# A change to a kernel

A Trainium2 kernel in raw Bass. Each change is traced through the code before it is run; then its result is given, and at the end why.

## The inputs

The reference program's inputs, by name, type and shape:

~~~text
x: float32 [4, 512, 256]
cond_2048: float32 [4, 512]
mask_BxSx1_fk1: float32 [4, 512, 1]
mask_BxS_ff1: float32 [4, 512]
L0_cond_ln_w: float32 [256]
L0_cond_ln_b: float32 [256]
L0_cond_Wq: float32 [256, 256]
L0_cond_bq: float32 [256]
L0_cond_Wk: float32 [256, 256]
L0_cond_bk: float32 [256]
L0_cond_Wv: float32 [256, 256]
L0_cond_bv: float32 [256]
L0_cond_W_emb: float32 [512, 512]
L0_cond_b_emb: float32 [512]
L0_cond_ln2_w: float32 [256]
L0_cond_ln2_b: float32 [256]
L0_cond_W_out: float32 [256, 256]
L0_cond_b_out: float32 [256]
L1_cond_norm_w: float32 [256]
L1_cond_norm_b: float32 [256]
L1_cond_q_w: float32 [256, 256]
L1_cond_q_b: float32 [256]
L1_cond_k_w: float32 [256, 256]
L1_cond_k_b: float32 [256]
L1_cond_v_w: float32 [256, 256]
L1_cond_v_b: float32 [256]
L1_cond_emb_w: float32 [512, 512]
L1_cond_emb_b: float32 [512]
L1_cond_sb_norm_w: float32 [256]
L1_cond_sb_norm_b: float32 [256]
L1_cond_out_w: float32 [256, 256]
L1_cond_out_b: float32 [256]
~~~

## The kernel

This version passes the check below. Parts that the changes do not touch are left out, as marked.

~~~python
from contextlib import ExitStack
import numpy as np
import concourse.bass as bass
from concourse import mybir
P = 128
B, T, D, TE = 4, 512, 256, 512
NT = T // P
KT = D // P
H0, DH0 = 8, 32
H1, DH1 = 16, 16
G, HG = 4, 4
EPS = 1e-5
MASKED = 1.0e6
N_COLS = 46
SPLIT = 6 * DH1
R_MASK = SPLIT
R_MAX = R_MASK + 3
K_MAX = R_MAX
K_EXP = R_MAX + 2
PROBS = 2
PLACES_Q = (slice(0, 3), slice(3, 5), slice(5, 6))
PLACES_K = (slice(1, 6, 2), slice(2, 5, 2), slice(0, 1))
F32 = mybir.dt.float32
BF16 = mybir.dt.bfloat16
ALU = mybir.AluOpType
ACT = mybir.ActivationFunctionType
AX = mybir.AxisListType
class Signal:
    def __init__(self, sem, per_batch):
        self.sem, self.per_batch = sem, per_batch
    def at(self, b, k):
        return b * self.per_batch + k
class Chain:
    def __init__(self, engine, steps, b):
        self.engine, self.steps, self.b, self.k = engine, steps, b, 0
# ... lines 36 to 39 left out
def build(nc, a, out):
    with ExitStack() as ctx:
        def sb(name, shape, dt=F32):
            return ctx.enter_context(nc.sbuf_tensor(name, shape, dt))
        def sem(name):
            return ctx.enter_context(nc.semaphore(name))
        def counted(name, per_batch):
            return Signal(sem(name), per_batch)
        consts = sb("consts", [P, 2 * P + B + 2])
        ident = consts[:, 0:P]
# ... lines 50 to 81 left out
        minus_half = sb("minus_half", [P, NT])
        eps_col = sb("eps_col", [P, NT])
        x = sb("x", [P, B, NT, D])
        xn = [sb("xn_in", [P, NT, D]), sb("xn_mid", [P, NT, D])]
        xn_t = sb("xn_t", [P, KT, T])
        stats = [sb(f"stats{i}", [P, NT, 6]) for i in range(2)]
        mean_var = [sb(f"mean_var{i}", [P, NT, 2]) for i in range(2)]
        var_eps = [sb(f"var_eps{i}", [P, NT]) for i in range(2)]
        rstd = [sb(f"rstd{i}", [P, NT]) for i in range(2)]
        spare = sb("spare", [P, 8])
        film_now = sb("film_now", [P, 2 * KT])
        mask_now = sb("mask_now", [P, NT])
        half_h = sb("half_h", [P, KT, T])
# ... lines 95 to 109 left out
        v1 = sb("v1", [P, NT, H1, 32])
# ... lines 111 to 118 left out
        qv = in_probs(0, 4).rearrange("p (n d) -> p n d", d=2 * D)
        k_exp = in_probs(4, KT).rearrange("p (f t) -> p f t", t=T)
        q_exp = in_probs(6, 2).rearrange("p (n d) -> p n d", d=D)
        q_t = sb("q_t", [P, KT, T])
        k_tok = sb("k_tok", [P, NT, D])
        mask0_wide = sb("mask0_wide", [P, T])
        att = sb("att", [P, KT, P])
# ... lines 126 to 128 left out
        q_max = sb("q_max", [P, NT, H0])
        q_sum = sb("q_sum", [P, NT * H0])
        q_rec = sb("q_rec", [P, NT * H0])
        ps = ctx.enter_context(nc.psum_tensor("ps", [P, 8, 512], F32))
        scratch = nc.dram_tensor("scratch", (KT, 2, SPLIT, P // DH1, T), BF16, kind="Internal").ap()
        mask1_scratch = nc.dram_tensor("mask1_scratch", (B, 3, T), BF16, kind="Internal").ap()
        SCORES = 0
        MAXIMA = 3
        OUTPUT = 5
        TURNED = 6
        SIDE = 7
# ... lines 140 to 144 left out
        s_v1_clear, s_bias1_read = sem("s_v1_clear"), sem("s_bias1_read")
# ... lines 146 to 148 left out
        rstd_ready = [counted(f"rstd_ready{i}", 1) for i in range(4)]
        xn_ready = [counted(f"xn_ready{i}", NT) for i in range(4)]
# ... lines 151 to 157 left out
        x_ready = [counted(f"x_ready{i}", 2) for i in range(2)]
# ... lines 159 to 161 left out
        qv_read = counted("qv_read", NT)
        k_max_ready = counted("k_max_ready", KT)
        k_exp_ready = counted("k_exp_ready", KT)
        q_cent_ready = counted("q_cent_ready", 1)
        q_exp_ready = counted("q_exp_ready", 1)
        v0_ready = counted("v0_ready", 1)
        k_tok_ps = counted("k_tok_ps", 1)
        k_tok_ready = counted("k_tok_ready", 1)
        q_t_ps = counted("q_t_ps", 1)
        q_t_ready = counted("q_t_ready", 1)
# ... lines 172 to 196 left out
        o_tp_ps = counted("o_tp_ps", G)
        y1_done = counted("y1_done", G)
        stored = counted("stored", 16)
        a_done = counted("a_done", 1)
        dve_a = counted("dve_a", 9)
        dve_b = counted("dve_b", 2)
        dve_pre = counted("dve_pre", 1)
        dve_att = counted("dve_att", 2 * G)
        norm_y = counted("norm_y", G)
        dve_post = counted("dve_post", 2)
        mask_now_ready = counted("mask_now_ready", 1)
        pool_norm = [counted(f"pool_norm{i}", 1) for i in range(4)]
        SETUP_POOL = 4
        STEPS = G * NT
        XN_PRE, QK_AT, XN_POST, OUT_AT, V_AT = (1, 2), ((3, 4), (7, 8)), (5, 6), (9, 10), (11, 12)
        SECOND_PART = (6, 10)
        block = ctx.enter_context(nc.Block())
        rows = lambda v: v.rearrange("(c p) n -> p c n", p=P)
        tokens_of = lambda b: x[:, bass.ds(b, 1), :, :].rearrange("p a n d -> p (a n) d")
        def first(b):
            return isinstance(b, int) and b == 0
        TURN_AT, ATT_AT, Y_AT, APPLY_AT, XN_AT, SILU_AT, LAST_AT = 0, 2, 4, 4, 6, 7, 9
        def layer0(engine, stage_a, both):
            stage_a(0)
            with engine.Fori(0, B - 1) as b:
                both(b)
# ... lines 223 to 231 left out
        def layer1(engine, turn, last_b):
            turn(0, None, None, last_b)
            turn(1, 0, None)
            with engine.Fori(1, B - 1) as b:
                turn(b + 1, b, b - 1)
            turn(None, B - 1, B - 2)
            turn(None, None, B - 1)
        @block.sync
        def _(sp):
            def load(name, dst, src):
                sp.dma_start(dst, src).then_inc(loaded[name], 16)
# ... lines 243 to 332 left out
        def _(pool):
            k0 = [0]
            def link(instruction):
                k0[0] += 1
                instruction.then_inc(s_setup_pool, 1)
                pool.wait_ge(s_setup_pool, k0[0])
            link(nc.gpsimd.memset(minus_half[:, :], -0.5))
            link(nc.gpsimd.memset(eps_col[:, :], EPS))
            def clear():
                link(nc.gpsimd.memset(q_stack[SPLIT:P, :, :], 1.0))
                link(nc.gpsimd.memset(k_stack[SPLIT:P, :, :], 1.0))
                assert k0[0] == SETUP_POOL
                pool.wait_ge(loaded["masks"], 2 * 16)
                link(nc.gpsimd.tensor_scalar(mask1_rest[:, 0, :], mask1_rows, 1.0, MASKED, ALU.subtract, ALU.mult))
                link(nc.gpsimd.tensor_copy(mask1_part[:, 0, :], mask1_rest[:, 0, :]))
                link(nc.gpsimd.tensor_tensor(mask1_rest[:, 1, :], mask1_rest[:, 0, :], mask1_part[:, 0, :], ALU.subtract))
                link(nc.gpsimd.tensor_copy(mask1_part[:, 1, :], mask1_rest[:, 1, :]))
                link(nc.gpsimd.tensor_tensor(mask1_rest[:, 2, :], mask1_rest[:, 1, :], mask1_part[:, 1, :], ALU.subtract))
                nc.gpsimd.tensor_copy(mask1_part[:, 2, :], mask1_rest[:, 2, :]).then_inc(s_mask_parts, 1)
            def norm(i, b):
                m = i % 2
                pool.wait_ge(stats_ready[i].sem, stats_ready[i].at(b, 1))
                nc.gpsimd.tensor_tensor(var_eps[m][:, :], mean_var[m][:, :, 1], eps_col[:, :], ALU.add).then_inc(pool_norm[i].sem, 1)
                pool.wait_ge(pool_norm[i].sem, pool_norm[i].at(b, 1))
                nc.gpsimd.tensor_tensor(rstd[m][:, :], var_eps[m][:, :], minus_half[:, :], ALU.pow).then_inc(rstd_ready[i].sem, 1)
            def plus_bias(layer, b):
                pool.wait_ge(xn_ready[2 * layer].sem, xn_ready[2 * layer].at(b, NT))
                nc.gpsimd.tensor_tensor(spare[:, 4:5], eps_col[:, 0:1], eps_col[:, 0:1], ALU.add)
                nc.gpsimd.tensor_tensor(tokens_of(b), tokens_of(b), bias_out[:, layer:layer + 1, :].to_broadcast([P, NT, D]),
                                        ALU.add).then_inc(plus_ready[layer].sem, 1)
            def stage_a(b):
                norm(0, b)
                pool.wait_ge(loaded["vectors"], 16)
                plus_bias(0, b)
                pool.wait_ge(plus_ready[0].sem, plus_ready[0].at(b, 1))
                clear()
                pool.wait_ge(loaded["x_rest"], 16)
            def both(b):
                norm(0, b + 1)
                plus_bias(0, b + 1)
                norm(1, b)
            layer0(pool, stage_a, both)
            def split(b, f):
                pool.wait_ge(part0_ready.sem, part0_ready.at(b, f + 1))
                nc.gpsimd.tensor_tensor(qk_rest[:, f, :, :], qk[:, f, :, :], qk_part[:, 0, f, :, :], ALU.subtract
                                        ).then_inc(rest_ready.sem, 1)
                pool.wait_ge(part1_ready.sem, part1_ready.at(b, f + 1))
                nc.gpsimd.tensor_tensor(qk_part[:, 2, f, :, :], qk_rest[:, f, :, :], qk_part[:, 1, f, :, :], ALU.subtract
                                        ).then_inc(part2_ready.sem, 1)
            def last_b(s):
                if s == Y_AT:
                    norm(1, B - 1)
            def turn(pre, att_b, post, beside=lambda s: None):
                if pre is not None:
                    norm(2, pre)
                for s in range(STEPS):
                    beside(s)
                if pre is not None:
                    plus_bias(1, pre)
                if post is not None:
                    norm(3, post)
                if pre is not None:
                    split(pre, 0)
                    split(pre, 1)
            layer1(pool, turn, last_b)
        @block.scalar
        def _(act):
            act.wait_ge(loaded["cols"], 16)
            nc.scalar.activation(cond_tanh[:, :, :], cond, ACT.Tanh, scale=0.5).then_inc(s_tanh_c, 1)
            def take_xn_t(layer, b, f, bank):
                act.wait_ge(tp_ready[2 * layer].sem, tp_ready[2 * layer].at(b, f + 1))
                nc.scalar.copy(xn_t[:, f, :], ps[:, bank, :]).then_inc(xnt_ready[layer].sem, 1)
            def modulate(layer, b, f, bank):
                act.wait_ge(tp_ready[2 * layer + 1].sem, tp_ready[2 * layer + 1].at(b, f + 1))
                nc.scalar.activation(half_h[:, f, :], ps[:, bank, :], ACT.Identity, bias=film_now[:, KT + f:KT + f + 1],
                                     scale=film_now[:, f:f + 1]).then_inc(half_ready[layer].sem, 1)
            def tanh(layer, b):
                act.wait_ge(half_ready[layer].sem, half_ready[layer].at(b, KT))
                nc.scalar.activation(tanh_h[:, :, :], half_h[:, :, :], ACT.Tanh).then_inc(tanh_ready[layer].sem, 1)
            def a_exp_k(b):
                for f in range(KT):
                    act.wait_ge(k_max_ready.sem, k_max_ready.at(b, f + 1))
                    nc.scalar.activation(k_exp[:, f, :], k_exp[:, f, :], ACT.Exp, bias=k_negmax[:, f:f + 1],
                                         accum_out=k_sum[:, f:f + 1]).then_inc(k_exp_ready.sem, 1)
            def a_exp_q(b):
                act.wait_ge(q_cent_ready.sem, q_cent_ready.at(b, 1))
                nc.scalar.activation(q_exp, qv[:, :, 0:D], ACT.Exp).then_inc(q_exp_ready.sem, 1)
            def b_take(b, bank):
                act.wait_ge(k_tok_ps.sem, k_tok_ps.at(b, 1))
                nc.scalar.copy(k_tok[:, :, :], ps[:, bank:bank + 2, :]).then_inc(k_tok_ready.sem, 1)
                act.wait_ge(q_t_ps.sem, q_t_ps.at(b, 1))
                nc.scalar.copy(q_t[:, :, :], ps[:, bank + 2:bank + 4, :]).then_inc(q_t_ready.sem, 1)
            def take_xn(b):
                for f in range(KT):
                    take_xn_t(0, b, f, f)
            def modulated(b, bank):
                for f in range(KT):
                    modulate(0, b, f, bank + f)
                tanh(0, b)
            def stage_a(b):
                take_xn(b)
                a_exp_k(b)
                for i in range(2):
                    act.wait_ge(s_part_ps, i + 1)
                    nc.scalar.copy(cond_part[:, i, :], ps[:, 6 + i, :]).then_inc(s_part, 1)
                act.wait_ge(s_part_ps, 3)
                nc.scalar.copy(bias_part, ps[:, 5, 0:D]).then_inc(s_part, 1)
                a_exp_q(b)
            def both(b):
                b_take(b, 4)
                take_xn(b + 1)
                a_exp_k(b + 1)
                modulated(b, 4)
                a_exp_q(b + 1)
            layer0(act, stage_a, both)
            def last_b(s):
                if s == TURN_AT:
                    b_take(B - 1, 0)
                if s == XN_AT:
                    modulated(B - 1, 0)
            def take_qk(b, f, side):
                act.wait_ge(qk_ps.sem, qk_ps.at(b, 2 * f + side + 1))
                nc.scalar.activation(qk[:, f, side, :], ps[:, SIDE, :], ACT.Identity, bias=bias_col[:, 1 + side, f:f + 1]
                                     ).then_inc(qk_ready.sem, 1)
# ... lines 457 to 509 left out
        def _(dve):
            k0 = [0]
            def link(instruction):
                k0[0] += 1
                instruction.then_inc(s_setup_dve, 1)
                dve.wait_ge(s_setup_dve, k0[0])
            def weights0():
                dve.wait_ge(loaded["cols"], 16)
                nc.vector.tensor_copy(ln_b_wide[:, :, :, :], ln_b[:, :, :].unsqueeze(3).to_broadcast([P, 2, KT, P])
                                      ).then_inc(s_wide, 1)
                dve.wait_ge(s_tanh_c, 1)
                link(nc.vector.memset(cond_t[:, :, :], 0.0))
                now = cond_t[:, :, 0:B]
                link(nc.vector.scalar_tensor_tensor(now, cond_tanh[:, :, :], 1.0, cond, ALU.add, ALU.mult))
                nc.vector.tensor_scalar(now, now, 0.5, None, ALU.mult).then_inc(s_cond_t, 1)
# ... lines 525 to 529 left out
            def biases0():
                dve.wait_ge(s_bias0_ps, 1)
                gains(0, (w_k0, w_qv0)).then_inc(s_weights0, 1)
                nc.vector.tensor_tensor(bias_col[:, 0, :], ps[:, 4, 0:KT], bias_col_in[:, 0, :], ALU.add)
                dve.wait_ge(loaded["vectors"], 16)
                link(nc.vector.tensor_tensor(bias_qv0[:, :], ps[:, 5, :], bias_qv0_in, ALU.add))
            def rest_of_setup():
                dve.wait_ge(loaded["ident"], 16)
                nc.vector.tensor_copy(ident_bf[:, :], ident).then_inc(s_ident_bf, 1)
                dve.wait_ge(s_bias1_ps, 1)
                nc.vector.tensor_tensor(bias_col[:, 1:3, :], ps[:, 4, 32:32 + 2 * KT].rearrange("p (i f) -> p i f", f=KT),
                                        bias_col_in[:, 1:3, :], ALU.add)
                nc.vector.tensor_tensor(bias_v1[:, :], ps[:, 5, D:2 * D], bias_v1_in, ALU.add)
                nc.vector.tensor_tensor(emb[:, :, :, :], ps[:, 4, 0:2 * 4 * B].rearrange("p (i o b) -> p i o b", i=2, o=4),
                                             b_emb[:, :, :].unsqueeze(3).to_broadcast([P, 2, 4, B]), ALU.add
                                        ).then_inc(s_bias1_read, 1)
                link(gains(1, (w_q1, w_k1, w_v1)))
                dve.wait_ge(s_bias1_read, 1)
                link(nc.vector.tensor_scalar(emb_s1[:, :, :, :], emb[:, :, 0:KT, :], 1.0, 0.5, ALU.add, ALU.mult))
                nc.vector.tensor_tensor(film[:, :, 0, :, :], emb_s1[:, :, :, :],
                                        ln2_w[:, :, :].unsqueeze(3).to_broadcast([P, 2, KT, B]), ALU.mult)
                link(nc.vector.tensor_tensor(emb_t[:, :, :, :], emb_s1[:, :, :, :],
                                             ln2_b[:, :, :].unsqueeze(3).to_broadcast([P, 2, KT, B]), ALU.mult))
                for i in range(2):
                    last = nc.vector.scalar_tensor_tensor(film[:, i, 1, :, :], emb[:, i, KT:2 * KT, :], 0.5,
                                                          emb_t[:, i, :, :], ALU.mult, ALU.add)
                last.then_inc(s_setup, 1)
                dve.wait_ge(s_setup, 1)
            def token_stats(i, src, n):
                return nc.vector.bn_stats(stats[i % 2][:, n, :], src[:, n, :])
# ... lines 560 to 565 left out
            def norm_stats(i, b, src, step):
                for n in range(NT):
                    last = token_stats(i, src, n)
                step(last)
                mean_and_variance(i, b)
# ... lines 571 to 577 left out
            def norm_apply(i, b, src):
                for n in range(NT):
                    norm_tile(i, b, src, n)
            def silu(layer, b, f):
                if f == 0:
                    dve.wait_ge(tanh_ready[layer].sem, tanh_ready[layer].at(b, 1))
                nc.vector.scalar_tensor_tensor(tanh_h[:, f, :], tanh_h[:, f, :], 1.0, half_h[:, f, :],
                                               ALU.add, ALU.mult).then_inc(silu_ready[layer].sem, 1)
            def residual(layer, b, j, bank):
                if j == 0:
                    dve.wait_ge(plus_ready[layer].sem, plus_ready[layer].at(b, 1))
                dve.wait_ge(out_ps[layer].sem, out_ps[layer].at(b, j + 1))
                tiles = x[:, bass.ds(b, 1), 2 * j:2 * j + 2, :].rearrange("p a n d -> p (a n) d")
                nc.vector.tensor_tensor(tiles, ps[:, bank, :].rearrange("p (n d) -> p n d", d=D), tiles,
                                        ALU.add).then_inc(x_ready[layer].sem, 1)
            def this_batch(dst, first, count, b):
                return nc.vector.tensor_copy(dst, by_batch[:, first:first + count, bass.ds(b, 1)].rearrange("p a b -> p (a b)"))
            class A:
                def __init__(self, b):
                    self.b, self.step = b, Chain(dve, dve_a, b)
                def stats(self):
                    norm_stats(0, self.b, tokens_of(self.b), self.step)
                def apply(self):
                    norm_apply(0, self.b, tokens_of(self.b))
                def mask(self):
                    dve.wait_ge(mask0_loaded.sem, mask0_loaded.at(self.b, 16))
                    self.step(nc.vector.tensor_scalar(mask0_wide[:, :], mask0_wide[:, :], 1.0, MASKED, ALU.subtract, ALU.mult))
                def keys(self, f):
                    dve.wait_ge(k0_ps.sem, k0_ps.at(self.b, f + 1))
                    self.step(nc.vector.scalar_tensor_tensor(k_exp[:, f, :], ps[:, 2 + f, :], bias_col[:, 0, f:f + 1],
                                                             mask0_wide[:, :], ALU.add, ALU.add))
                    nc.vector.tensor_reduce(k_negmax[:, f:f + 1], k_exp[:, f, :], AX.X, ALU.max, negate=True
                                            ).then_inc(k_max_ready.sem, 1)
                    if f == KT - 1:
                        self.step(this_batch(mask_now[:, :], 8, NT, self.b))
                def take_qv(self, n):
                    dve.wait_ge(qv_ps.sem, qv_ps.at(self.b, n + 1))
                    nc.vector.tensor_tensor(qv[:, n, :], ps[:, n, :], bias_qv0[:, :], ALU.add).then_inc(qv_read.sem, 1)
                def centre(self):
                    dve.wait_ge(qv_read.sem, qv_read.at(self.b, NT))
                    q_in = qv[:, :, 0:D].rearrange("p n (h l) -> p n h l", l=DH0)
                    self.step(nc.vector.tensor_reduce(q_max[:, :, :], q_in, AX.X, ALU.max))
                    for n in range(NT):
                        last = nc.vector.tensor_tensor(q_in[:, n], q_in[:, n],
                                                       q_max[:, n, :].unsqueeze(2).to_broadcast([P, H0, DH0]), ALU.subtract)
                    last.then_inc(q_cent_ready.sem, 1)
                    for n in range(NT):
                        last = nc.vector.tensor_scalar(qv[:, n, D:2 * D], qv[:, n, D:2 * D], mask_now[:, n:n + 1], None, ALU.mult)
                    last.then_inc(v0_ready.sem, 1)
                def sums(self):
                    dve.wait_ge(q_exp_ready.sem, q_exp_ready.at(self.b, 1))
                    self.step(nc.vector.tensor_reduce(q_sum[:, :], q_exp.rearrange("p n (h l) -> p (n h) l", l=DH0), AX.X, ALU.add))
                    self.step(nc.vector.reciprocal(q_rec[:, :], q_sum[:, :]))
                    dve.wait_ge(k_exp_ready.sem, k_exp_ready.at(self.b, KT))
                    self.step(nc.vector.reciprocal(k_rec[:, :], k_sum[:, :]))
                    assert self.step.k == dve_a.per_batch, self.step.k
                    this_batch(film_now[:, :], 0, 2 * KT, self.b).then_inc(a_done.sem, 1)
            class Bst:
                def __init__(self, b, bank):
                    self.b, self.step, self.bank = b, Chain(dve, dve_b, b), bank
                def attention(self):
                    dve.wait_ge(att_ps.sem, att_ps.at(self.b, 1))
                    for f in range(KT):
                        last = nc.vector.scalar_tensor_tensor(att[:, f, :], ps[:, self.bank, f * P:(f + 1) * P], k_rec[:, f:f + 1],
                                                              block_diag, ALU.mult, ALU.mult)
                    last.then_inc(att_ready.sem, 1)
                def output(self):
                    dve.wait_ge(y_ps.sem, y_ps.at(self.b, 1))
                    self.step(nc.vector.tensor_tensor(y[:, :, :].rearrange("p n (h l) -> p (n h) l", l=DH0),
                                                      ps[:, self.bank + 2:self.bank + 4, :].rearrange("p n (h l) -> p (n h) l", l=DH0),
                                                      q_rec[:, :].unsqueeze(2).to_broadcast([P, NT * H0, DH0]), ALU.mult))
                    norm_stats(1, self.b, y, self.step)
                    assert self.step.k == dve_b.per_batch
                def apply(self):
                    norm_apply(1, self.b, y)
                def silu(self):
                    for f in range(KT):
                        silu(0, self.b, f)
                def residual(self):
                    for j in range(2):
                        residual(0, self.b, j, self.bank + 2 + j)
            def stage_a(b):
                weights0()
                st = A(b)
                dve.wait_ge(loaded["x_first"], 16)
                st.stats()
                st.apply()
                biases0()
                st.mask()
                for f in range(KT):
                    if f == KT - 1:
                        dve.wait_ge(loaded["masks"], 2 * 16)
                    st.keys(f)
                for n in range(NT):
                    st.take_qv(n)
                st.centre()
                rest_of_setup()
                st.sums()
                dve.wait_ge(loaded["x_rest"], 16)
            def both(b):
                new, old = A(b + 1), Bst(b, 4)
                new.stats()
                old.attention()
                new.apply()
                new.mask()
                old.output()
                new.keys(0)
                new.keys(1)
                old.apply()
                for n in range(NT):
                    new.take_qv(n)
                old.silu()
                new.centre()
                old.residual()
                new.sums()
            layer0(dve, stage_a, both)
            nc.vector.memset(v1[:, :, :, :], 0.0).then_inc(s_v1_clear, 1)
            dve.wait_ge(s_v1_clear, 1)
            nc.vector.memset(v1[:, :, :, DH1:DH1 + 1], 1.0)
            last_stage = Bst(B - 1, 0)
            def last_b(s):
                if s == ATT_AT:
                    last_stage.attention()
                if s == Y_AT:
                    last_stage.output()
                if s == APPLY_AT:
                    last_stage.apply()
                if s == SILU_AT:
                    last_stage.silu()
                if s == LAST_AT:
                    last_stage.residual()
            def maximum(b, g, m, n):
                i = (g * HG + m) * NT + n
                dve.wait_ge(a_ps.sem, a_ps.at(b, i + 1))
                nc.vector.tensor_reduce(row_max[:, g, n, m:m + 1], ps[:, MAXIMA + i % 2, :], AX.X, ALU.max
                                        ).then_inc(a_read.sem, 1)
# ... lines 714 to 807 left out
        def _(pe):
# ... lines 809 to 819 left out
            def rest_of_setup():
                pe.wait_ge(qv_read.sem, 1)
                pe.wait_ge(loaded["w_emb"], 2 * 16)
                pe.wait_ge(s_cond_t, 1)
                for i in range(2):
                    for c in range(TE // P):
                        last = mm(ps[32 * c:32 * c + 32, 6 + i, :], cond_t[:, c, :], w_emb[i][:, c, :], start=True, stop=True)
                    last.then_inc(s_part_ps, 1)
                pe.wait_ge(loaded["w_qkv1"], 3 * 16)
                bias_row(ps[:, 5, D:2 * D], w_v1, 1)
                for side, wt in enumerate((w_q1, w_k1)):
                    for f in range(KT):
                        c = KT * side + f
                        last = mm(ps[32 * c:32 * c + 32, 5, 0:D], ln_b_wide[:, 1, f, 0:32], wt[:, f, :], start=True, stop=True)
                last.then_inc(s_part_ps, 1)
                for i in range(2):
                    pe.wait_ge(s_part, i + 1)
                    for o in range(4):
                        q = (i * 4 + o) * B
                        mm(ps[:, 4, q:q + B], cond_part[:, i, o * P:(o + 1) * P], sum_batches, start=True, stop=True)
                pe.wait_ge(s_part, 3)
                for o in range(KT):
                    last = mm(ps[:, 4, 32 + o:32 + 2 * KT:KT], bias_part[:, o * P:(o + 1) * P], sum_sides, start=True, stop=True)
                last.then_inc(s_bias1_ps, 1)
                pe.wait_ge(loaded["w_out"], 2 * 16)
                pe.wait_ge(s_bias1_read, 1)
# ... lines 846 to 851 left out
            def turn_xn(i, b, f, bank):
                for n in range(NT):
                    if f == 0:
                        pe.wait_ge(xn_ready[i].sem, xn_ready[i].at(b, n + 1))
                    last = nc.tensor.transpose(ps[:, bank, n * P:(n + 1) * P], xn[i % 2][:, n, f * P:(f + 1) * P], ident)
                last.then_inc(tp_ready[i].sem, 1)
# ... lines 858 to 868 left out
            def tokens(out_cols, left, wt, n, width):
                for f in range(KT):
                    last = mm(out_cols, left[:, f, n * P:(n + 1) * P], wt[:, f, 0:width], start=(f == 0), stop=(f == KT - 1))
                return last
            def project_out(layer, b, j, bank):
                pe.wait_ge(silu_ready[layer].sem, silu_ready[layer].at(b, KT))
                for n in (2 * j, 2 * j + 1):
                    last = tokens(ps[:, bank, (n % 2) * D:(n % 2 + 1) * D], tanh_h, w_out[layer], n, D)
                last.then_inc(out_ps[layer].sem, 1)
            def a_turn(b):
                for f in range(KT):
                    turn_xn(0, b, f, f)
            def a_keys(b):
                pe.wait_ge(xnt_ready[0].sem, xnt_ready[0].at(b, KT))
                for o in range(KT):
                    features(2 + o, w_k0, o).then_inc(k0_ps.sem, 1)
            def a_qv(b, tiles):
                for n in tiles:
                    if n >= 2:
                        pe.wait_ge(k_max_ready.sem, k_max_ready.at(b, n - 1))
                    tokens(ps[:, n, :], xn_t, w_qv0, n, 2 * D).then_inc(qv_ps.sem, 1)
            def b_turn(b, bank):
                pe.wait_ge(k_exp_ready.sem, k_exp_ready.at(b, KT))
                pe.wait_ge(q_exp_ready.sem, q_exp_ready.at(b, 1))
                for n in range(NT):
                    for f in range(KT):
                        c = (n % 2) * D + f * P
                        last = nc.tensor.transpose(ps[:, bank + n // 2, c:c + P], k_exp[:, f, n * P:(n + 1) * P], ident)
                last.then_inc(k_tok_ps.sem, 1)
                pe.wait_ge(a_done.sem, a_done.at(b, 1))
                for f in range(KT):
                    for n in range(NT):
                        last = nc.tensor.transpose(ps[:, bank + 2 + f, n * P:(n + 1) * P], q_exp[:, n, f * P:(f + 1) * P], ident)
                last.then_inc(q_t_ps.sem, 1)
            def b_attention(b, bank):
                pe.wait_ge(k_tok_ready.sem, k_tok_ready.at(b, 1))
                pe.wait_ge(v0_ready.sem, v0_ready.at(b, 1))
                for f in range(KT):
                    for n in range(NT):
                        last = mm(ps[:, bank, f * P:(f + 1) * P], k_tok[:, n, f * P:(f + 1) * P],
                                  qv[:, n, D + f * P:D + (f + 1) * P], start=(n == 0), stop=(n == NT - 1))
                last.then_inc(att_ps.sem, 1)
            def b_output(b, bank):
                pe.wait_ge(att_ready.sem, att_ready.at(b, 1))
                pe.wait_ge(q_t_ready.sem, q_t_ready.at(b, 1))
                for n in range(NT):
                    for f in range(KT):
                        c = (n % 2) * D + f * P
                        last = mm(ps[:, bank + 2 + n // 2, c:c + P], q_t[:, f, n * P:(n + 1) * P], att[:, f, :], start=True, stop=True)
                last.then_inc(y_ps.sem, 1)
            def b_turn_xn(b, bank):
                for f in range(KT):
                    turn_xn(1, b, f, bank + f)
            def b_project(b, bank):
                for j in range(2):
                    project_out(0, b, j, bank + 2 + j)
            def stage_a(b):
                a_turn(b)
                pe.wait_ge(s_weights0, 1)
                a_keys(b)
                a_qv(b, range(NT))
                rest_of_setup()
            def both(b):
                b_turn(b, 4)
                b_attention(b, 4)
                a_turn(b + 1)
                b_output(b, 4)
                a_keys(b + 1)
                a_qv(b + 1, (0, 1))
                b_turn_xn(b, 4)
                a_qv(b + 1, (2, 3))
                b_project(b, 4)
            layer0(pe, stage_a, both)
            pe.wait_ge(s_ident_bf, 1)
            pe.wait_ge(s_setup, 1)
            pe.wait_ge(s_setup_pool, SETUP_POOL)
            def last_b(s):
                if s == TURN_AT:
                    b_turn(B - 1, 0)
                if s == ATT_AT:
                    b_attention(B - 1, 0)
                if s == Y_AT:
                    b_output(B - 1, 0)
                if s == XN_AT:
                    b_turn_xn(B - 1, 0)
                if s == LAST_AT:
                    b_project(B - 1, 0)
                if s == LAST_AT + 1:
                    pe.wait_ge(x_ready[0].sem, x_ready[0].at(B - 1, 2))
            def maximum(b, g, m, n):
                h = g * HG + m
                if m == 0 and n == 0:
                    pe.wait_ge(stack_loaded[g].sem, stack_loaded[g].at(b, 3 * 16))
                i = h * NT + n
                if i >= 2:
                    pe.wait_ge(a_read.sem, a_read.at(b, i - 1))
                elif not first(b):
                    pe.wait_ge(a_read.sem, a_read.at(b - 1, STEPS * HG + i - 1))
                mm(ps[:, MAXIMA + i % 2, :], q_stack[0:K_MAX, h, n * P:(n + 1) * P], k_stack[0:K_MAX, h, :],
                   start=True, stop=True).then_inc(a_ps.sem, 1)
# ... lines 969 to 1097 left out
_INS = ['x', 'mask_BxSx1_fk1', 'mask_BxS_ff1', 'L0_cond_Wq', 'L0_cond_Wk', 'L0_cond_Wv', 'L0_cond_W_emb', 'L0_cond_W_out',
        'L1_cond_q_w', 'L1_cond_k_w', 'L1_cond_v_w', 'L1_cond_emb_w', 'L1_cond_out_w']
def kernel(**inputs):
# ... lines 1101 to 1122 left out
    aps = {name: nc.dram_tensor(f"in_{name}", v.shape, mybir.dt.from_np(v.dtype), kind="ExternalInput").ap()
           for name, v in arrays.items()}
    out = nc.dram_tensor("out_0", (B, T, D), F32, kind="ExternalOutput").ap()
# ... lines 1126 to 1129 left out
~~~

## The check

Each version is built for the chip and then run in the instruction-level simulator with its race detector on. The run must end, and the outputs must be finite and agree with the reference within bounds. A version can fail by a data race, a semaphore race, a deadlock, NaN or inf, wrong values, a read of memory that it has not written, or a refusal by the build. The simulator fills memory that was never written with NaN and refuses most reads of bytes that still belong to an earlier tile. The race detector takes semaphore waits and drains, with what follows from them, as order. Queue order serves between TensorE's matmuls and transposes, except in the row-tile case below; on another engine it does not order a compute instruction's write after an earlier compute instruction's read, whatever the distance. It also counts as data races, when nothing orders them, two engines on one PSUM bank and 32-partition quadrant, reads included; two matmuls from different row tiles of one tiling mode into one bank and quadrant; and two Pool instructions in which different Q7 cores both read or both write the same 16 partitions, the cores being counted from each operand's start partition. A wait on an engine's compute instruction covers its earlier compute instructions. Most reads of SBUF or PSUM bytes last written under another tensor's name are refused, padding included.

## Change 1, to the kernel above

~~~diff
--- before.py
+++ after.py
@@ -88,6 +88,9 @@
         mean_var = [sb(f"mean_var{i}", [P, NT, 2]) for i in range(2)]
         var_eps = [sb(f"var_eps{i}", [P, NT]) for i in range(2)]
         rstd = [sb(f"rstd{i}", [P, NT]) for i in range(2)]
+        mean_rstd = [sb(f"mean_rstd{i}", [P, NT]) for i in range(2)]
+        shift = [sb(f"shift{i}", [P, NT]) for i in range(2)]
+        minus_one = sb("minus_one", [P, NT])
         spare = sb("spare", [P, 8])
         film_now = sb("film_now", [P, 2 * KT])
         mask_now = sb("mask_now", [P, NT])
@@ -162,9 +165,9 @@
         qv_read = counted("qv_read", NT)
         k_max_ready = counted("k_max_ready", KT)
         k_exp_ready = counted("k_exp_ready", KT)
-        q_cent_ready = counted("q_cent_ready", 1)
-        q_exp_ready = counted("q_exp_ready", 1)
-        v0_ready = counted("v0_ready", 1)
+        q_cent_ready = counted("q_cent_ready", 2)
+        q_exp_ready = counted("q_exp_ready", 2)
+        v0_ready = counted("v0_ready", NT)
         k_tok_ps = counted("k_tok_ps", 1)
         k_tok_ready = counted("k_tok_ready", 1)
         q_t_ps = counted("q_t_ps", 1)
@@ -197,16 +200,15 @@
         o_tp_ps = counted("o_tp_ps", G)
         y1_done = counted("y1_done", G)
         stored = counted("stored", 16)
-        a_done = counted("a_done", 1)
-        dve_a = counted("dve_a", 9)
-        dve_b = counted("dve_b", 2)
+        dve_a = counted("dve_a", 7)
+        dve_b = counted("dve_b", 5)
         dve_pre = counted("dve_pre", 1)
         dve_att = counted("dve_att", 2 * G)
         norm_y = counted("norm_y", G)
         dve_post = counted("dve_post", 2)
         mask_now_ready = counted("mask_now_ready", 1)
-        pool_norm = [counted(f"pool_norm{i}", 1) for i in range(4)]
-        SETUP_POOL = 4
+        pool_norm = [counted(f"pool_norm{i}", 3 if i < 2 else 1) for i in range(4)]
+        SETUP_POOL = 5
         STEPS = G * NT
         XN_PRE, QK_AT, XN_POST, OUT_AT, V_AT = (1, 2), ((3, 4), (7, 8)), (5, 6), (9, 10), (11, 12)
         SECOND_PART = (6, 10)
@@ -215,7 +217,7 @@
         tokens_of = lambda b: x[:, bass.ds(b, 1), :, :].rearrange("p a n d -> p (a n) d")
         def first(b):
             return isinstance(b, int) and b == 0
-        TURN_AT, ATT_AT, Y_AT, APPLY_AT, XN_AT, SILU_AT, LAST_AT = 0, 2, 4, 4, 6, 7, 9
+        TURN_AT, ATT_AT, Y_AT, NORM_AT, XN_AT, SILU_AT, LAST_AT = 0, 1, 2, 3, 6, 7, 8
         def layer0(engine, stage_a, both):
             stage_a(0)
             with engine.Fori(0, B - 1) as b:
@@ -338,6 +340,7 @@
                 pool.wait_ge(s_setup_pool, k0[0])
             link(nc.gpsimd.memset(minus_half[:, :], -0.5))
             link(nc.gpsimd.memset(eps_col[:, :], EPS))
+            link(nc.gpsimd.memset(minus_one[:, :], -1.0))
             def clear():
                 link(nc.gpsimd.memset(q_stack[SPLIT:P, :, :], 1.0))
                 link(nc.gpsimd.memset(k_stack[SPLIT:P, :, :], 1.0))
@@ -354,7 +357,15 @@
                 pool.wait_ge(stats_ready[i].sem, stats_ready[i].at(b, 1))
                 nc.gpsimd.tensor_tensor(var_eps[m][:, :], mean_var[m][:, :, 1], eps_col[:, :], ALU.add).then_inc(pool_norm[i].sem, 1)
                 pool.wait_ge(pool_norm[i].sem, pool_norm[i].at(b, 1))
-                nc.gpsimd.tensor_tensor(rstd[m][:, :], var_eps[m][:, :], minus_half[:, :], ALU.pow).then_inc(rstd_ready[i].sem, 1)
+                root = nc.gpsimd.tensor_tensor(rstd[m][:, :], var_eps[m][:, :], minus_half[:, :], ALU.pow)
+                if i >= 2:
+                    root.then_inc(rstd_ready[i].sem, 1)
+                    return
+                root.then_inc(pool_norm[i].sem, 1)
+                pool.wait_ge(pool_norm[i].sem, pool_norm[i].at(b, 2))
+                nc.gpsimd.tensor_tensor(mean_rstd[m][:, :], mean_var[m][:, :, 0], rstd[m][:, :], ALU.mult).then_inc(pool_norm[i].sem, 1)
+                pool.wait_ge(pool_norm[i].sem, pool_norm[i].at(b, 3))
+                nc.gpsimd.tensor_tensor(shift[m][:, :], mean_rstd[m][:, :], minus_one[:, :], ALU.mult).then_inc(rstd_ready[i].sem, 1)
             def plus_bias(layer, b):
                 pool.wait_ge(xn_ready[2 * layer].sem, xn_ready[2 * layer].at(b, NT))
                 nc.gpsimd.tensor_tensor(spare[:, 4:5], eps_col[:, 0:1], eps_col[:, 0:1], ALU.add)
@@ -387,12 +398,11 @@
                     norm(2, pre)
                 for s in range(STEPS):
                     beside(s)
-                if pre is not None:
-                    plus_bias(1, pre)
                 if post is not None:
                     norm(3, post)
                 if pre is not None:
                     split(pre, 0)
+                    plus_bias(1, pre)
                     split(pre, 1)
             layer1(pool, turn, last_b)
         @block.scalar
@@ -402,6 +412,11 @@
             def take_xn_t(layer, b, f, bank):
                 act.wait_ge(tp_ready[2 * layer].sem, tp_ready[2 * layer].at(b, f + 1))
                 nc.scalar.copy(xn_t[:, f, :], ps[:, bank, :]).then_inc(xnt_ready[layer].sem, 1)
+            def norm_apply(i, b, src):
+                act.wait_ge(rstd_ready[i].sem, rstd_ready[i].at(b, 1))
+                for n in range(NT):
+                    nc.scalar.activation(xn[i % 2][:, n, :], src[:, n, :], ACT.Identity, bias=shift[i % 2][:, n:n + 1],
+                                         scale=rstd[i % 2][:, n:n + 1]).then_inc(xn_ready[i].sem, 1)
             def modulate(layer, b, f, bank):
                 act.wait_ge(tp_ready[2 * layer + 1].sem, tp_ready[2 * layer + 1].at(b, f + 1))
                 nc.scalar.activation(half_h[:, f, :], ps[:, bank, :], ACT.Identity, bias=film_now[:, KT + f:KT + f + 1],
@@ -414,14 +429,19 @@
                     act.wait_ge(k_max_ready.sem, k_max_ready.at(b, f + 1))
                     nc.scalar.activation(k_exp[:, f, :], k_exp[:, f, :], ACT.Exp, bias=k_negmax[:, f:f + 1],
                                          accum_out=k_sum[:, f:f + 1]).then_inc(k_exp_ready.sem, 1)
-            def a_exp_q(b):
-                act.wait_ge(q_cent_ready.sem, q_cent_ready.at(b, 1))
-                nc.scalar.activation(q_exp, qv[:, :, 0:D], ACT.Exp).then_inc(q_exp_ready.sem, 1)
-            def b_take(b, bank):
+            def a_half(b, j):
+                for n in (2 * j, 2 * j + 1):
+                    act.wait_ge(qv_read.sem, qv_read.at(b, n + 1))
+                    nc.scalar.activation(qv[:, n, D:2 * D], qv[:, n, D:2 * D], ACT.Copy, scale=mask_now[:, n:n + 1]
+                                         ).then_inc(v0_ready.sem, 1)
+                act.wait_ge(q_cent_ready.sem, q_cent_ready.at(b, j + 1))
+                nc.scalar.activation(q_exp[:, 2 * j:2 * j + 2, :], qv[:, 2 * j:2 * j + 2, 0:D], ACT.Exp
+                                     ).then_inc(q_exp_ready.sem, 1)
+            def b_take(b, bank, q_bank):
                 act.wait_ge(k_tok_ps.sem, k_tok_ps.at(b, 1))
                 nc.scalar.copy(k_tok[:, :, :], ps[:, bank:bank + 2, :]).then_inc(k_tok_ready.sem, 1)
                 act.wait_ge(q_t_ps.sem, q_t_ps.at(b, 1))
-                nc.scalar.copy(q_t[:, :, :], ps[:, bank + 2:bank + 4, :]).then_inc(q_t_ready.sem, 1)
+                nc.scalar.copy(q_t[:, :, :], ps[:, q_bank:q_bank + 2, :]).then_inc(q_t_ready.sem, 1)
             def take_xn(b):
                 for f in range(KT):
                     take_xn_t(0, b, f, f)
@@ -430,6 +450,7 @@
                     modulate(0, b, f, bank + f)
                 tanh(0, b)
             def stage_a(b):
+                norm_apply(0, b, tokens_of(b))
                 take_xn(b)
                 a_exp_k(b)
                 for i in range(2):
@@ -437,17 +458,23 @@
                     nc.scalar.copy(cond_part[:, i, :], ps[:, 6 + i, :]).then_inc(s_part, 1)
                 act.wait_ge(s_part_ps, 3)
                 nc.scalar.copy(bias_part, ps[:, 5, 0:D]).then_inc(s_part, 1)
-                a_exp_q(b)
+                for j in range(2):
+                    a_half(b, j)
             def both(b):
-                b_take(b, 4)
+                b_take(b, 4, 2)
+                norm_apply(0, b + 1, tokens_of(b + 1))
                 take_xn(b + 1)
+                norm_apply(1, b, y)
                 a_exp_k(b + 1)
                 modulated(b, 4)
-                a_exp_q(b + 1)
+                for j in range(2):
+                    a_half(b + 1, j)
             layer0(act, stage_a, both)
             def last_b(s):
                 if s == TURN_AT:
-                    b_take(B - 1, 0)
+                    b_take(B - 1, 0, OUTPUT)
+                if s == NORM_AT:
+                    norm_apply(1, B - 1, y)
                 if s == XN_AT:
                     modulated(B - 1, 0)
             def take_qk(b, f, side):
@@ -597,8 +624,6 @@
                     self.b, self.step = b, Chain(dve, dve_a, b)
                 def stats(self):
                     norm_stats(0, self.b, tokens_of(self.b), self.step)
-                def apply(self):
-                    norm_apply(0, self.b, tokens_of(self.b))
                 def mask(self):
                     dve.wait_ge(mask0_loaded.sem, mask0_loaded.at(self.b, 16))
                     self.step(nc.vector.tensor_scalar(mask0_wide[:, :], mask0_wide[:, :], 1.0, MASKED, ALU.subtract, ALU.mult))
@@ -613,95 +638,90 @@
                 def take_qv(self, n):
                     dve.wait_ge(qv_ps.sem, qv_ps.at(self.b, n + 1))
                     nc.vector.tensor_tensor(qv[:, n, :], ps[:, n, :], bias_qv0[:, :], ALU.add).then_inc(qv_read.sem, 1)
-                def centre(self):
-                    dve.wait_ge(qv_read.sem, qv_read.at(self.b, NT))
-                    q_in = qv[:, :, 0:D].rearrange("p n (h l) -> p n h l", l=DH0)
-                    self.step(nc.vector.tensor_reduce(q_max[:, :, :], q_in, AX.X, ALU.max))
-                    for n in range(NT):
+                def centre(self, j):
+                    dve.wait_ge(qv_read.sem, qv_read.at(self.b, 2 * j + 2))
+                    two = slice(2 * j, 2 * j + 2)
+                    q_in = qv[:, two, 0:D].rearrange("p n (h l) -> p n h l", l=DH0)
+                    self.step(nc.vector.tensor_reduce(q_max[:, two, :], q_in, AX.X, ALU.max))
+                    for n in range(2):
                         last = nc.vector.tensor_tensor(q_in[:, n], q_in[:, n],
-                                                       q_max[:, n, :].unsqueeze(2).to_broadcast([P, H0, DH0]), ALU.subtract)
+                                                       q_max[:, 2 * j + n, :].unsqueeze(2).to_broadcast([P, H0, DH0]), ALU.subtract)
                     last.then_inc(q_cent_ready.sem, 1)
-                    for n in range(NT):
-                        last = nc.vector.tensor_scalar(qv[:, n, D:2 * D], qv[:, n, D:2 * D], mask_now[:, n:n + 1], None, ALU.mult)
-                    last.then_inc(v0_ready.sem, 1)
-                def sums(self):
-                    dve.wait_ge(q_exp_ready.sem, q_exp_ready.at(self.b, 1))
-                    self.step(nc.vector.tensor_reduce(q_sum[:, :], q_exp.rearrange("p n (h l) -> p (n h) l", l=DH0), AX.X, ALU.add))
-                    self.step(nc.vector.reciprocal(q_rec[:, :], q_sum[:, :]))
+                    assert j == 0 or self.step.k == dve_a.per_batch
+            class Bst:
+                def __init__(self, b, bank, wide):
+                    self.b, self.step, self.bank, self.wide = b, Chain(dve, dve_b, b), bank, wide
+                def attention(self):
+                    this_batch(film_now[:, :], 0, 2 * KT, self.b)
                     dve.wait_ge(k_exp_ready.sem, k_exp_ready.at(self.b, KT))
                     self.step(nc.vector.reciprocal(k_rec[:, :], k_sum[:, :]))
-                    assert self.step.k == dve_a.per_batch, self.step.k
-                    this_batch(film_now[:, :], 0, 2 * KT, self.b).then_inc(a_done.sem, 1)
-            class Bst:
-                def __init__(self, b, bank):
-                    self.b, self.step, self.bank = b, Chain(dve, dve_b, b), bank
-                def attention(self):
                     dve.wait_ge(att_ps.sem, att_ps.at(self.b, 1))
                     for f in range(KT):
                         last = nc.vector.scalar_tensor_tensor(att[:, f, :], ps[:, self.bank, f * P:(f + 1) * P], k_rec[:, f:f + 1],
                                                               block_diag, ALU.mult, ALU.mult)
                     last.then_inc(att_ready.sem, 1)
+                def sums(self):
+                    dve.wait_ge(q_exp_ready.sem, q_exp_ready.at(self.b, 2))
+                    self.step(nc.vector.tensor_reduce(q_sum[:, :], q_exp.rearrange("p n (h l) -> p (n h) l", l=DH0), AX.X, ALU.add))
+                    self.step(nc.vector.reciprocal(q_rec[:, :], q_sum[:, :]))
                 def output(self):
                     dve.wait_ge(y_ps.sem, y_ps.at(self.b, 1))
                     self.step(nc.vector.tensor_tensor(y[:, :, :].rearrange("p n (h l) -> p (n h) l", l=DH0),
-                                                      ps[:, self.bank + 2:self.bank + 4, :].rearrange("p n (h l) -> p (n h) l", l=DH0),
+                                                      ps[:, self.wide:self.wide + 2, :].rearrange("p n (h l) -> p (n h) l", l=DH0),
                                                       q_rec[:, :].unsqueeze(2).to_broadcast([P, NT * H0, DH0]), ALU.mult))
                     norm_stats(1, self.b, y, self.step)
                     assert self.step.k == dve_b.per_batch
-                def apply(self):
-                    norm_apply(1, self.b, y)
                 def silu(self):
                     for f in range(KT):
                         silu(0, self.b, f)
                 def residual(self):
                     for j in range(2):
-                        residual(0, self.b, j, self.bank + 2 + j)
+                        residual(0, self.b, j, self.wide + j)
             def stage_a(b):
                 weights0()
                 st = A(b)
                 dve.wait_ge(loaded["x_first"], 16)
                 st.stats()
-                st.apply()
+                nc.vector.memset(v1[:, :, :, :], 0.0).then_inc(s_v1_clear, 1)
+                dve.wait_ge(s_v1_clear, 1)
+                nc.vector.memset(v1[:, :, :, DH1:DH1 + 1], 1.0)
                 biases0()
                 st.mask()
                 for f in range(KT):
                     if f == KT - 1:
                         dve.wait_ge(loaded["masks"], 2 * 16)
                     st.keys(f)
-                for n in range(NT):
-                    st.take_qv(n)
-                st.centre()
+                for j in range(2):
+                    st.take_qv(2 * j)
+                    st.take_qv(2 * j + 1)
+                    st.centre(j)
                 rest_of_setup()
-                st.sums()
                 dve.wait_ge(loaded["x_rest"], 16)
             def both(b):
-                new, old = A(b + 1), Bst(b, 4)
+                new, old = A(b + 1), Bst(b, 4, 6)
                 new.stats()
                 old.attention()
-                new.apply()
                 new.mask()
+                old.sums()
                 old.output()
                 new.keys(0)
                 new.keys(1)
-                old.apply()
-                for n in range(NT):
-                    new.take_qv(n)
+                new.take_qv(0)
+                new.take_qv(1)
+                new.centre(0)
                 old.silu()
-                new.centre()
+                new.take_qv(2)
+                new.take_qv(3)
+                new.centre(1)
                 old.residual()
-                new.sums()
             layer0(dve, stage_a, both)
-            nc.vector.memset(v1[:, :, :, :], 0.0).then_inc(s_v1_clear, 1)
-            dve.wait_ge(s_v1_clear, 1)
-            nc.vector.memset(v1[:, :, :, DH1:DH1 + 1], 1.0)
-            last_stage = Bst(B - 1, 0)
+            last_stage = Bst(B - 1, 0, OUTPUT)
             def last_b(s):
                 if s == ATT_AT:
                     last_stage.attention()
                 if s == Y_AT:
+                    last_stage.sums()
                     last_stage.output()
-                if s == APPLY_AT:
-                    last_stage.apply()
                 if s == SILU_AT:
                     last_stage.silu()
                 if s == LAST_AT:
@@ -887,7 +907,7 @@
                     if n >= 2:
                         pe.wait_ge(k_max_ready.sem, k_max_ready.at(b, n - 1))
                     tokens(ps[:, n, :], xn_t, w_qv0, n, 2 * D).then_inc(qv_ps.sem, 1)
-            def b_turn(b, bank):
+            def b_turn(b, bank, q_bank):
                 pe.wait_ge(k_exp_ready.sem, k_exp_ready.at(b, KT))
                 pe.wait_ge(q_exp_ready.sem, q_exp_ready.at(b, 1))
                 for n in range(NT):
@@ -895,33 +915,33 @@
                         c = (n % 2) * D + f * P
                         last = nc.tensor.transpose(ps[:, bank + n // 2, c:c + P], k_exp[:, f, n * P:(n + 1) * P], ident)
                 last.then_inc(k_tok_ps.sem, 1)
-                pe.wait_ge(a_done.sem, a_done.at(b, 1))
-                for f in range(KT):
-                    for n in range(NT):
-                        last = nc.tensor.transpose(ps[:, bank + 2 + f, n * P:(n + 1) * P], q_exp[:, n, f * P:(f + 1) * P], ident)
+                pe.wait_ge(q_exp_ready.sem, q_exp_ready.at(b, 2))
+                for n in range(NT):
+                    for f in range(KT):
+                        last = nc.tensor.transpose(ps[:, q_bank + f, n * P:(n + 1) * P], q_exp[:, n, f * P:(f + 1) * P], ident)
                 last.then_inc(q_t_ps.sem, 1)
             def b_attention(b, bank):
                 pe.wait_ge(k_tok_ready.sem, k_tok_ready.at(b, 1))
-                pe.wait_ge(v0_ready.sem, v0_ready.at(b, 1))
+                pe.wait_ge(v0_ready.sem, v0_ready.at(b, NT))
                 for f in range(KT):
                     for n in range(NT):
                         last = mm(ps[:, bank, f * P:(f + 1) * P], k_tok[:, n, f * P:(f + 1) * P],
                                   qv[:, n, D + f * P:D + (f + 1) * P], start=(n == 0), stop=(n == NT - 1))
                 last.then_inc(att_ps.sem, 1)
-            def b_output(b, bank):
+            def b_output(b, wide):
                 pe.wait_ge(att_ready.sem, att_ready.at(b, 1))
                 pe.wait_ge(q_t_ready.sem, q_t_ready.at(b, 1))
                 for n in range(NT):
                     for f in range(KT):
                         c = (n % 2) * D + f * P
-                        last = mm(ps[:, bank + 2 + n // 2, c:c + P], q_t[:, f, n * P:(n + 1) * P], att[:, f, :], start=True, stop=True)
+                        last = mm(ps[:, wide + n // 2, c:c + P], q_t[:, f, n * P:(n + 1) * P], att[:, f, :], start=True, stop=True)
                 last.then_inc(y_ps.sem, 1)
             def b_turn_xn(b, bank):
                 for f in range(KT):
                     turn_xn(1, b, f, bank + f)
-            def b_project(b, bank):
+            def b_project(b, wide):
                 for j in range(2):
-                    project_out(0, b, j, bank + 2 + j)
+                    project_out(0, b, j, wide + j)
             def stage_a(b):
                 a_turn(b)
                 pe.wait_ge(s_weights0, 1)
@@ -929,32 +949,31 @@
                 a_qv(b, range(NT))
                 rest_of_setup()
             def both(b):
-                b_turn(b, 4)
+                b_turn(b, 4, 2)
+                a_turn(b + 1)
                 b_attention(b, 4)
-                a_turn(b + 1)
-                b_output(b, 4)
+                pe.wait_ge(q_t_ready.sem, q_t_ready.at(b, 1))
                 a_keys(b + 1)
+                b_output(b, 6)
                 a_qv(b + 1, (0, 1))
                 b_turn_xn(b, 4)
                 a_qv(b + 1, (2, 3))
-                b_project(b, 4)
+                b_project(b, 6)
             layer0(pe, stage_a, both)
             pe.wait_ge(s_ident_bf, 1)
             pe.wait_ge(s_setup, 1)
             pe.wait_ge(s_setup_pool, SETUP_POOL)
             def last_b(s):
                 if s == TURN_AT:
-                    b_turn(B - 1, 0)
+                    b_turn(B - 1, 0, OUTPUT)
                 if s == ATT_AT:
                     b_attention(B - 1, 0)
                 if s == Y_AT:
-                    b_output(B - 1, 0)
+                    b_output(B - 1, OUTPUT)
                 if s == XN_AT:
                     b_turn_xn(B - 1, 0)
                 if s == LAST_AT:
-                    b_project(B - 1, 0)
-                if s == LAST_AT + 1:
-                    pe.wait_ge(x_ready[0].sem, x_ready[0].at(B - 1, 2))
+                    b_project(B - 1, OUTPUT)
             def maximum(b, g, m, n):
                 h = g * HG + m
                 if m == 0 and n == 0:
~~~

### Trace

1. The diff, hunk by hunk.
- New SBUF `mean_rstd` and `shift`, two tensors each, and `minus_one`, 16 bytes per partition a tensor.
- `q_cent_ready`, `q_exp_ready` count 2 per batch and `v0_ready` NT; `a_done` is gone; `dve_a` 7, `dve_b` 5, `pool_norm[0..1]` 3, `SETUP_POOL` 5; the step constants move.
- Pool: `minus_one` memset; `norm` for i<2 adds two multiplies; `plus_bias(1, pre)` moves behind `split(pre, 0)`.
- ACT: takes over `norm_apply` for i=0,1 and the V mask; the exp of q is in halves; `b_take` gets `q_bank`.
- DVE: centre in halves, `sums` and `k_rec` move to `Bst`, `film_now` moves, the `v1` memsets move to `stage_a`.
- PE: q transposes go to banks 2,3 in the loop and 5,6 in the last batch; `b_output` and `b_project` use 6,7 in the loop and 5,6 in the last batch; `both` is reordered; the wait on `x_ready[0]` goes.

2. Counts. `A` steps: stats 1, mask 1, keys 2, `this_batch` 1, centre 2, total 7. `Bst`: `k_rec` 1, sums 2, output 1, stats 1, total 5. Pool setup links before the assert: 3 memsets plus 2, so 5. All agree.

3. Does ACT read `shift` and `rstd` too early or does Pool overwrite them too soon? `rstd` increments `pool_norm`, Pool waits for 3b+2 and then 3b+3, and `shift` increments `rstd_ready`, so both are complete. For i=0, `norm(0, b+1)` follows `plus_bias(0, b)`, which waits for `xn_ready[0]` at 4b+4, incremented by the ACT reads. For i=1, the next stats need `y_ps`, PE needs `q_t_ready(b+1)`, and that ACT copy follows `norm_apply(1, b)`. Closed.

4. DVE no longer waits for `rstd_ready[0]`; can it overwrite `mean_var[0]` while Pool reads the mean? `keys` waits for `k0_ps`, PE waits for `xnt_ready`, and ACT produced that after `rstd_ready[0]`. For `mean_var[1]`, `silu` waits for `tanh_ready`, which follows ACT's `norm_apply(1, b)`. Both close. `xn[0]` is rewritten by ACT only after `take_xn_t` waited for `tp_ready[0]` at KT; `xn[1]` likewise after `modulate`.

5. `mask_now` is now read by ACT in `a_half`. The next write, in `keys(1)`, follows `old.sums`, which waits for `q_exp_ready` at 2b+2, behind the ACT reads. The first read waits for `qv_read`, a later DVE instruction than the write. `film_now` at `attention(b)` follows `silu(b-1)`, whose tanh followed the modulates. The new ACT operands are SBUF columns of [P,1], and the Trainium skill lists scale and bias as per-partition pointers. Nothing printed shows a refusal for `ACT.Copy` with such a scale.

6. Does `both` deadlock? DVE `stats(b+1)` feeds Pool and then ACT, whose `b_take(b)` is fed by PE's `b_turn`, issued first. `a_turn(b+1)` then gets `xn_ready`, `b_attention` runs, DVE gives `att_ready`, `a_keys` gets `xnt_ready`, `b_output` gives `y_ps`. DVE goes on to stats 1 and Pool to `norm(1, b)`. ACT applies it and then handles keys. No cycle.

7. PSUM inside the loop, b=1.
- Banks 2,3 (q transposes): the last reader was `take_qv(1, 2..3)`. The wait `q_exp_ready` at 4 follows `q_cent_ready`, which follows those reads.
- Banks 0,1 (`a_turn(2)`): covered by the same wait.
- Bank 4: `k_tok_ready` covers `b_attention`; `att_ready` covers `b_turn_xn`.
- Banks 2,3 (`a_keys`): the added wait on `q_t_ready`.
- Banks 6,7 (`b_output(1)`): readers `residual(0, 0, j, 6+j)`; `att_ready(1)` comes from DVE after that residual.
The loop closes. For b=0, setup's reads of banks 4 to 7 are behind `s_part` and `s_bias1_read`.

8. The last batch uses other banks: `b_turn(B - 1, 0, OUTPUT)` with `OUTPUT = 5`. Its k transposes go to banks 0,1, whose readers `take_qv(3, 0..1)` are behind the wait `q_exp_ready` at 7. Its q transposes go to `q_bank + f`, banks 5 and 6. Bank 5 was last read by ACT's `modulate(0, 2, 1, 5)`; PE's `b_project(2, 6)` waited for `silu_ready`, behind tanh, so bank 5 closes.

9. Who read bank 6 last? In `both(2)`, `Bst(b, 4, 6)` runs `residual(0, 2, 0, 6)`, a DVE `tensor_tensor` reading `ps[:, 6, :]`, then j=1 on bank 7. Does PE wait for that read before its q transposes of batch 3 write bank 6?
- `pe.wait_ge(k_exp_ready.sem, ...)`: ACT after `k_max_ready`, from DVE `keys`, before the residual.
- `pe.wait_ge(q_exp_ready.sem, q_exp_ready.at(b, 2))`, value 8: ACT's `a_half(3, 1)` waits for `q_cent_ready` at 8, incremented by `new.centre(1)`. DVE's order is `new.centre(1)`, then `old.residual()`. The increment therefore precedes the residual.
- `project_out` waited for `silu_ready(2)`, also before the residual.
- `s_ident_bf`, `s_setup` and `s_setup_pool` are met during setup.
The removed line `pe.wait_ge(a_done.sem, a_done.at(b, 1))` waited for DVE's `new.sums()`, which stood after `old.residual()`. No printed wait replaces that order.

10. Could something left out order it? PE's `turn` is left out; the printed code puts `b_turn` at `TURN_AT` 0, while `XN_PRE` is (1, 2), so no layer 1 transpose is due before step 0. A wait at the head of the unseen `turn` cannot be excluded but nothing printed indicates one. `layer0` prints a `Fori` per engine and no barrier. The residual for j=0 itself waits for `out_ps[0]` at 5 and then runs beside PE's project j=1 and the transposes. So DVE's read of bank 6 and PE's write of it, over all quadrants, have no order. The Trainium skill's PSUM page says the hardware does not arbitrate two engines on one bank and quadrant.

11. The remaining places. The removed `x_ready[0]` wait guarded the last residual, now on banks 5,6; the later writers of those banks are in left-out code, so that stays open. The moved `plus_bias(1, pre)` serves a residual two turns later, and it still precedes the next `norm(2)`; it closes. `v1` is its own tensor, cleared earlier; it closes.

12. Weighing. Buffers, counts and loop banks close. What remains is bank 6 at the hand-over from the loop to the last batch: batch 2's `residual` read against batch 3's q transposes, without the order that `a_done` gave. The absence of order does not depend on timing, so the race detector should report it unless a hidden wait stands at the start of PE's `turn`. The second risk is the dropped `x_ready[0]` wait, of the same class and later. The forecast is a data race on PSUM.

Verdict before the run: it fails with a data race (chance of passing: 17 in 100).

### Result

The version failed with a data race.

~~~text
PsumBankConflict: PSUM bank conflict (core 0): PE WRITE(ps) and the earlier DVE READ(ps) both use PSUM bank 6, partitions 0-31, and nothing orders them: the earlier instruction is DVE instruction #186 and engine PE is only synchronized with DVE instructions through #185.
Prior Instruction I-1803 : DVE TensorTensor out=[dt.float32@x_set:R[DVE_tmp_1808][[4096, 128], [1, 512]]] in=[dt.float32@ps_set+3072:[[4096, 128], [1, 512]], dt.float32@x_set:R[DVE_tmp_1808][[4096, 128], [1, 512]]] op=AluOpType.add  update:S[x_ready0]++1
Current Instruction I-3040 :  PE Matmult out=[dt.float32@ps_set+3072:[[4096, 128], [1, 128]]] in=[dt.float32@consts_set:[[262, 128], [1, 128]], dt.float32@probs_set+3200:[[4096, 128], [1, 128]]] start_tensor_calc=True stop_tensor_calc=True is_transpose=True tile_size=(128, 128) tile_position=(0, 0) 
~~~

## Trying a fix

Step 9 found this fault: DVE #186 is batch 2's `residual` read of `ps[:, 6, :]`, incrementing `x_ready[0]`; I-3040 is batch 3's q transpose into bank 6 via `OUTPUT = 5`. PE is synchronized only through #185, one instruction short.

~~~diff
--- before.py
+++ after.py
@@ -964,4 +964,5 @@
             pe.wait_ge(s_setup, 1)
             pe.wait_ge(s_setup_pool, SETUP_POOL)
+            pe.wait_ge(x_ready[0].sem, x_ready[0].at(B - 2, 2))
             def last_b(s):
                 if s == TURN_AT:
~~~

The new wait asks for 2 * 2 + 2 = 6, reached when both residual reads of batch 2, banks 6 and 7, are complete. Both `b_project` calls they need are issued earlier, so no deadlock follows, and increments 7 and 8 depend on PE work behind the wait. The loop keeps its order. The remaining risk is a hidden conflict on banks 5 or 6 in left-out layer 1 code, where the last batch now sits without the old `x_ready[0]` wait. Chance of passing: 76 in 100.

The patched version passed the check.

The run confirms that this wait orders the pair in the simulator; the patched version was not run on a chip. It cures the fault but adds more order than this pair needs: batch 3's k transposes into banks 0,1 wait too, and 6 includes bank 7's read where 5 covers bank 6. That overlap is given up. "Both `b_project` calls" is wrong: one call makes two `project_out` calls. The layer 1 risk was a guess at left-out lines.

## Why change 1 failed

The deciding rule is that TensorE may not write a PSUM bank and quadrant while VectorE reads it; it comes from the check and from the Trainium skill's PSUM page. Before the change the `a_done` wait stood in front of the q transposes, and they wrote banks 2,3 in the last batch. A run on a chip could go wrong when the accesses overlap: that page reports an error and wrong data (not run).

The trace in hindsight. The forecast was right. Steps 8 and 9 decided it and hold: the increment that PE waits for precedes the residual. Step 10 set aside a hidden wait at the head of the left-out `turn`; the result settles that none ordered this pair. Its "`out_ps[0]` at 5" assumes two counts per batch, since that declaration is not printed. Step 11 left the removed `x_ready[0]` wait open because later writers are left out; the patched version also lacks that wait at `LAST_AT + 1`, and its run reported no race there, which settles nothing about the chip.

To carry over. When a wait is removed or a write moves to another PSUM bank, find the last reads of that bank on other engines, including across a loop's exit, and check that a remaining wait counts an increment that comes with or after them, rather than one just before them.
